# A change to a kernel

A Trainium2 kernel in Tile for eight cores. Each change is traced through the code before it is run; then its result is given, and at the end why.

## The inputs

From the reference program:

~~~python
kernel_name = 'mk_seq_preln_d1_jaxref_r4_123956'
~~~

The reference program's inputs, by name, type and shape, before any split over the cores:

~~~text
L0_attn_hidden_states: bfloat16 [2, 2048, 256]
L0_attn_Wq: bfloat16 [256, 256]
L0_attn_bq: bfloat16 [256]
L0_attn_Wqa: bfloat16 [256, 16]
L0_attn_bqa: bfloat16 [16]
L0_attn_Wk: bfloat16 [256, 256]
L0_attn_bk: bfloat16 [256]
L0_attn_Wka: bfloat16 [256, 16]
L0_attn_bka: bfloat16 [16]
L0_attn_Wt: bfloat16 [256, 256]
L0_attn_bt: bfloat16 [256]
L0_ffn_norm_weight: bfloat16 [256]
L0_ffn_router_w: bfloat16 [8, 256]
L0_ffn_sw1: bfloat16 [256, 1024]
L0_ffn_sb1: bfloat16 [1024]
L0_ffn_sw2: bfloat16 [1024, 256]
L0_ffn_sb2: bfloat16 [256]
L0_ffn_ew1: bfloat16 [8, 256, 1024]
L0_ffn_eb1: bfloat16 [8, 1024]
L0_ffn_ew2: bfloat16 [8, 1024, 256]
L0_ffn_eb2: bfloat16 [8, 256]
~~~

## The kernel

This version passes the check below.

~~~python
from contextlib import ExitStack
from concourse import mybir
from concourse.replica_groups import get_cc_xor_peer_info
import concourse.bass as bass
bf = mybir.dt.bfloat16
f32 = mybir.dt.float32
i16 = mybir.dt.int16
i32 = mybir.dt.int32
u32 = mybir.dt.uint32
ALU = mybir.AluOpType
ACT = mybir.ActivationFunctionType
AX = mybir.AxisListType
ENG = mybir.EngineType
def input_shard_spec():
    return {"L0_attn_hidden_states": ("core_a", ("core_b", "hbm"), None)}
def kernel(tc, ins, outs):
    nc = tc.nc
    out = outs[0]
    G = [list(range(8))]
    V, S, P, T = nc.vector, nc.scalar, nc.gpsimd, nc.tensor
    pid = V.partition_id()
    b4 = V.snap((pid // 4) * 4, min_val=0, max_val=4)
    b4s = S.snap((S.partition_id() // 4) * 4, min_val=0, max_val=4)
    x_in = ins["L0_attn_hidden_states"]
    def after(late, early):
        tc.add_manual_dep(late.ins, early.ins.name,
                          mybir.DependencyInfo(mybir.DependencyClass.Sync, mybir.DependencyReason.DATA), reason="pace")
    with ExitStack() as es:
        cp = es.enter_context(tc.sbuf_pool(name="const", bufs=1))
        wp = es.enter_context(tc.sbuf_pool(name="wts", bufs=1))
        sp = es.enter_context(tc.sbuf_pool(name="work", bufs=1))
        pacc = es.enter_context(tc.psum_pool(name="pacc", bufs=1))
        pmm = es.enter_context(tc.psum_pool(name="pmm", bufs=1))
        psm = es.enter_context(tc.psum_pool(name="psm", bufs=1))
        es.enter_context(tc.manual_schedule(engines={ENG.PE, ENG.SP, ENG.DVE, ENG.Activation, ENG.Pool}))
        turn = {"mm": 0, "sm": 0, "g": 0, "xga": 0}
        def ring(pool, shape, dt, name, n):
            turn[name] += 1
            return pool.tile(shape, dt, name=name, tag=f"{name}{turn[name] % n}")
        def mm(shape, dt=f32):
            return ring(pmm, shape, dt, "mm", 4)
        def sm(shape, dt=f32):
            return ring(psm, shape, dt, "sm", 2)
        def wt(name, shape):
            return wp.tile(shape, bf, name=name)
        bj = cp.tile([128, 10], f32, name="bj")
        V.memset(bj[:], 0.0)
        V.tensor_copy(bj[:, 8:9], bj[:, bass.ds(b4, 1)])
        kd = "(k p) n -> p k n"
        xb = sp.tile([128, 4, 256], bf, name="xb")
        xsrc = x_in[0].rearrange("(p a) d -> p a d", a=4)
        Wq, Wk, Wt_ = wt("Wq", [128, 2, 256]), wt("Wk", [128, 2, 256]), wt("Wt", [128, 2, 256])
        Wqa, Wka = wt("Wqa", [128, 2, 16]), wt("Wka", [128, 2, 16])
        nc.sync.dma_start(out=xb[:, 0:2], in_=xsrc[:, 0:2])
        nc.scalar.dma_start(out=Wq[:], in_=ins["L0_attn_Wq"][:, :].rearrange(kd, p=128))
        nc.sync.dma_start(out=xb[:, 2:4], in_=xsrc[:, 2:4])
        nc.scalar.dma_start(out=Wqa[:], in_=ins["L0_attn_Wqa"][:, :].rearrange(kd, p=128))
        nc.sync.dma_start(out=Wk[:], in_=ins["L0_attn_Wk"][:, :].rearrange(kd, p=128))
        vecs = wt("vecs", [128, 4, 2])
        nc.sync.dma_start(out=Wka[:], in_=ins["L0_attn_Wka"][:, :].rearrange(kd, p=128))
        for i, n in enumerate(("L0_attn_bq", "L0_attn_bk", "L0_ffn_norm_weight", "L0_attn_bt")):
            nc.sync.dma_start(out=vecs[:, i], in_=ins[n][:].rearrange("(k p) -> p k", p=128))
        nc.sync.dma_start(out=Wt_[:], in_=ins["L0_attn_Wt"][:, :].rearrange(kd, p=128))
        rw, rows = wt("rw", [8, 256]), wt("rows", [128, 256])
        P.memset(rows[:], 0.0)
        nc.sync.dma_start(out=rw[:], in_=ins["L0_ffn_router_w"][:, :])
        for i, n in enumerate(("L0_attn_bq", "L0_attn_bt")):
            nc.sync.dma_start(out=rows[i:i + 1, :], in_=ins[n][:].unsqueeze(0))
        sb1, eb1, eb2, sb2 = wt("sb1", [8, 128]), wt("eb1", [64, 128]), wt("eb2", [8, 256]), wt("sb2", [128, 256])
        sw1, sw2 = wt("sw1", [128, 2, 1024]), wt("sw2", [128, 8, 256])
        w2r = "(m p) n -> p m n"
        early = wp.tile([128, 4, 2048], bf, name="ew_early", tag="ew_early")
        ew1 = [early[:, 2 * e].rearrange("p (k n) -> p k n", k=2) for e in range(2)]
        ew2 = [early[:, 2 * e + 1].rearrange("p (m n) -> p m n", m=8) for e in range(2)]
        ew1 += [wt(f"ew1_{e}", [128, 2, 1024])[:] for e in range(2, 8)]
        ew2 += [wt(f"ew2_{e}", [128, 8, 256])[:] for e in range(2, 8)]
        def load_big(t, src, gate):
            after(nc.sync.dma_start(out=t, in_=src), gate)
        def load_expert(e, which, gate):
            if which == 1:
                load_big(ew1[e], ins["L0_ffn_ew1"][e].rearrange(kd, p=128), gate)
            else:
                load_big(ew2[e], ins["L0_ffn_ew2"][e].rearrange(w2r, m=8), gate)
        onesb = cp.tile([128, 128], bf, name="onesb")
        P.memset(onesb[:], 1.0)
        identb = cp.tile([128, 128], bf, name="identb")
        P.affine_select(out=identb[:], in_=onesb[:], compare_op=ALU.is_equal, fill=0.0, base=0,
                        pattern=[[-1, 128]], channel_multiplier=1)
        cneg = cp.tile([128, 256], bf, name="cneg")
        P.memset(cneg[:], -1.0 / 256.0)
        Cm = cp.tile([128, 2, 256], bf, name="Cm")
        P.affine_select(out=Cm[:], in_=cneg[:].unsqueeze(1).to_broadcast([128, 2, 256]), compare_op=ALU.not_equal,
                        fill=255.0 / 256.0, base=0, pattern=[[128, 2], [-1, 256]], channel_multiplier=1)
        expo = cp.tile([128, 4], f32, name="expo")
        P.memset(expo[:], -0.5)
        mone = cp.tile([128, 4], f32, name="mone")
        P.memset(mone[:], -1.0)
        onesf = cp.tile([128, 128], f32, name="onesf")
        P.memset(onesf[:], 1.0)
        warm = cp.tile([128, 1], f32, name="warm")
        S.activation(warm[:], onesb[:, 0:1], ACT.Exp)
        S.copy(bj[:, 9:10], bj[:, bass.ds(b4s, 1)])
        st = sp.tile([128, 4, 6], f32, name="st")
        mv = sp.tile([128, 4, 2], f32, name="mv")
        rs1 = sp.tile([128, 4], f32, name="rs1")
        xT = sp.tile([128, 2, 512], bf, name="xT")
        def tr_w(W):
            pt = mm([128, 2, 256], bf)
            for ki in range(2):
                for ko in range(2):
                    T.transpose(pt[:, ko, ki * 128:(ki + 1) * 128], W[:, ki, ko * 128:(ko + 1) * 128], identb[:])
            return pt
        def center(W, transposed):
            pt = mm([128, 2, 256])
            for j in range(2):
                for k in range(2):
                    if transposed:
                        T.matmul(pt[:, j], lhsT=W[:, k, j * 128:(j + 1) * 128], rhs=Cm[:, k], start=(k == 0), stop=(k == 1))
                    else:
                        T.matmul(pt[:, j], lhsT=Cm[:, k, j * 128:(j + 1) * 128], rhs=W[:, k], start=(k == 0), stop=(k == 1))
            return pt
        def wtile(name):
            return wp.tile([128, 2, 256], bf, name=name)
        def proj(Wc, a, pt):
            for k in range(2):
                T.matmul(pt[:], lhsT=xT[:, k, a * 128:(a + 1) * 128], rhs=Wc[:, k], start=(k == 0), stop=(k == 1))
        def stats(a):
            V.bn_stats(out=st[:, a], in_=xb[:, a])
            V.bn_aggr(out=mv[:, a], in_=st[:, a])
        def xT_half(h):
            pt = mm([128, 2, 256], bf)
            for a in range(2):
                for k in range(2):
                    T.transpose(pt[:, k, a * 128:(a + 1) * 128], xb[:, 2 * h + a, k * 128:(k + 1) * 128], identb[:])
            return pt
        def warm_pe(n):
            pt = mm([128, 128])
            for _ in range(n):
                T.matmul(pt[:], lhsT=onesb[:], rhs=onesb[:], start=True, stop=True)
        warm_pe(17)
        p0 = xT_half(0)
        S.copy(xT[:, :, 0:256], p0[:])
        pWqT = center(Wq, True)
        WqTc = wtile("WqTc")
        S.copy(WqTc[:], pWqT[:])
        p1 = xT_half(1)
        ve1 = sp.tile([128, 4], f32, name="ve1")
        def bn(a):
            V.bn_stats(out=st[:, a], in_=xb[:, a])
        def ag(a):
            V.bn_aggr(out=mv[:, a], in_=st[:, a])
        def rstd(h):
            sl = slice(2 * h, 2 * h + 2)
            V.tensor_scalar(out=ve1[:, sl], in0=mv[:, sl, 1], scalar1=1e-5, scalar2=None, op0=ALU.add)
            P.tensor_tensor(out=rs1[:, sl], in0=ve1[:, sl], in1=expo[:, sl], op=ALU.pow)
        bn(0)
        bn(1)
        ag(0)
        ag(1)
        bn(2)
        rstd(0)
        bn(3)
        ag(2)
        ag(3)
        rstd(1)
        V.tensor_copy(xT[:, :, 256:512], p1[:])
        hm0 = cp.tile([128, 2, 16], f32, name="hm0")
        hm = cp.tile([128, 2, 16], f32, name="hm")
        P.affine_select(out=hm0[:], in_=onesf[:, :32].rearrange("p (k h) -> p k h", k=2), compare_op=ALU.is_ge, fill=0.0, base=0,
                        pattern=[[128, 2], [-16, 16]], channel_multiplier=1)
        P.affine_select(out=hm[:], in_=hm0[:], compare_op=ALU.is_ge, fill=0.0, base=15,
                        pattern=[[-128, 2], [16, 16]], channel_multiplier=-1)
        warm_pe(3)
        pf = sm([128, 2, 16])
        for ki in range(2):
            for ko in range(2):
                T.matmul(pf[:, ki], lhsT=WqTc[:, ko, ki * 128:(ki + 1) * 128], rhs=Wqa[:, ko], start=(ko == 0), stop=(ko == 1))
        Wqq = sp.tile([128, 2, 16], bf, name="Wqq")
        V.tensor_scalar(out=Wqq[:], in0=pf[:], scalar1=0.25, scalar2=None, op0=ALU.mult)
        Wqc = wtile("Wqc")
        def center_rows(j):
            pt = mm([128, 256])
            for k in range(2):
                T.matmul(pt[:], lhsT=Cm[:, k, j * 128:(j + 1) * 128], rhs=Wq[:, k], start=(k == 0), stop=(k == 1))
            S.copy(Wqc[:, j], pt[:])
        center_rows(0)
        triu = cp.tile([128, 128], bf, name="triu")
        P.affine_select(out=triu[:], in_=onesb[:], compare_op=ALU.is_gt, fill=0.0, base=0,
                        pattern=[[1, 128]], channel_multiplier=-1)
        iot = cp.tile([128, 256], i16, name="iot")
        P.iota(iot[:], pattern=[[1, 256]], base=0, channel_multiplier=0)
        reset = cp.tile([128, 4, 9], f32, name="reset")
        P.memset(reset[:], 1.0)
        P.memset(reset[:, :, 0:1], 0.0)
        mask9 = cp.tile([128, 4, 9], bf, name="mask9")
        P.memset(mask9[:], 0.0)
        mask = mask9[:, :, 1:9]
        xt = [sp.tile([128, 2, 512], bf, name=f"xt{a}") for a in range(4)]
        for a in range(4):
            P.memset(xt[a][:, :, 256:512], 0.0)
        io8 = cp.tile([128, 8, 8], f32, name="io8")
        P.iota(io8[:], pattern=[[0, 8], [1, 8]], base=0, channel_multiplier=0, allow_small_or_imprecise_dtypes=True)
        def score_mm(LT, W):
            ps = sm([128, 4, 16])
            for a in range(4):
                for k in range(2):
                    T.matmul(ps[:, a], lhsT=LT[:, k, a * 128:(a + 1) * 128], rhs=W[:, k], start=(k == 0), stop=(k == 1))
            return ps
        def b4h(ap):
            return ap.unsqueeze(1).to_broadcast([128, 4, 16])
        def soft_max(ps, tag, fill1, fill2, fill3):
            sc = sp.tile([128, 4, 16], f32, name="sc" + tag)
            V.tensor_tensor(out=sc[:], in0=ps[:], in1=rs1[:].unsqueeze(2).to_broadcast([128, 4, 16]), op=ALU.mult)
            m16 = sp.tile([128, 16], bf, name="m16" + tag)
            V.tensor_reduce(out=m16[:], in_=sc[:].rearrange("p a h -> p h a"), axis=AX.X, op=ALU.max)
            pT = sm([16, 128], bf)
            T.transpose(pT[:], m16[:], identb[:])
            fill1()
            nm = sp.tile([16, 1], bf, name="nm" + tag)
            V.tensor_reduce(out=nm[:], in_=pT[:], axis=AX.X, op=ALU.max, negate=True)
            pa = sm([128, 2, 3, 16])
            T.matmul(pa[:, :, 2], lhsT=nm[:].to_broadcast([16, 128]), rhs=identb[:16, :16].unsqueeze(1).to_broadcast([16, 2, 16]), start=True, stop=True)
            fill2()
            d = sp.tile([128, 4, 16], f32, name="d" + tag)
            V.tensor_tensor(out=d[:], in0=sc[:], in1=b4h(pa[:, 0, 2]), op=ALU.add)
            E = sp.tile([128, 4, 16], bf, name="E" + tag)
            S.activation(E[:], d[:], ACT.Exp)
            fill3()
            return E, pa
        def pool_send(E, pa, tok, tag):
            for j in range(2):
                for a in range(4):
                    T.matmul(pa[:, j, 0], lhsT=tok[:, a, j * 128:(j + 1) * 128], rhs=E[:, a], start=(a == 0), stop=(a == 3))
            for a in range(4):
                T.matmul(pa[:, :, 1], lhsT=onesb[:], rhs=E[:, a].unsqueeze(1).to_broadcast([128, 2, 16]), start=(a == 0), stop=(a == 3))
            t = sp.tile([128, 2, 3, 16], f32, name="t" + tag)
            V.tensor_tensor(out=t[:], in0=pa[:], in1=hm[:].unsqueeze(2).to_broadcast([128, 2, 3, 16]), op=ALU.mult)
            pay = sp.tile([128, 6], f32, name="pay" + tag)
            V.tensor_reduce(out=pay[:], in_=t[:].rearrange("p k j h -> p (k j) h"), axis=AX.X, op=ALU.add)
            al = sp.tile([128, 8, 6], f32, name="al" + tag)
            with tc.collective(replica_groups=G, shared_outs=[al[:]], sems=1) as cc:
                (recv,) = cc.sems
                inc = cc.remote_dma_broadcast_einops(al[:], pay[:], remote_sem=recv, repeat="R p f -> S p R f")
                cc.wait_inc(recv, inc, acquire=[al[:]])
            return al
        def combine(al, tag):
            my = al[:, bass.ds(b4, 4), :].rearrange("p r (k j) -> p r k j", k=2)
            my_s = al[:, bass.ds(b4s, 4), :].rearrange("p r (k j) -> p r k j", k=2)
            M = sp.tile([128, 2], f32, name="M" + tag)
            first = V.tensor_reduce(out=M[:], in_=my[:, :, :, 2].rearrange("p r k -> p k r"), axis=AX.X, op=ALU.min)
            F2 = sp.tile([128, 4, 2], f32, name="F2" + tag)
            for k in range(2):
                S.activation(F2[:, :, k], my_s[:, :, k, 2], ACT.Exp, scale=-1.0, bias=M[:, k:k + 1])
            W = sp.tile([128, 4, 2, 2], f32, name="W" + tag)
            V.tensor_tensor(out=W[:], in0=my[:, :, :, 0:2], in1=F2[:].unsqueeze(3).to_broadcast([128, 4, 2, 2]), op=ALU.mult)
            R = sp.tile([128, 2, 2], f32, name="R" + tag)
            V.tensor_reduce(out=R[:], in_=W[:].rearrange("p r k j -> p k j r"), axis=AX.X, op=ALU.add)
            ri = sp.tile([128, 2], f32, name="ri" + tag)
            V.reciprocal(ri[:], R[:, :, 1])
            return R[:, :, 0], ri, first
        Qt = sp.tile([128, 4, 256], bf, name="Qt")
        Kt = sp.tile([128, 4, 256], bf, name="Kt")
        Wkc = wtile("Wkc")
        def evac_tok(eng, dst, a, pt):
            if eng is S:
                S.activation(dst[:, a], pt[:], ACT.Copy, scale=rs1[:, a:a + 1])
            else:
                V.tensor_scalar(out=dst[:, a], in0=pt[:], scalar1=rs1[:, a:a + 1], scalar2=None, op0=ALU.mult)
        ps = score_mm(xT, Wqq)
        center_rows(1)
        def tok_tile(Wc, dst, a, eng):
            pt = mm([128, 256])
            proj(Wc, a, pt)
            return lambda: evac_tok(eng, dst, a, pt)
        late = []
        def fq1():
            tok_tile(Wqc, Qt, 0, S)()
            tok_tile(Wqc, Qt, 1, S)()
        def fq2():
            late.append(tok_tile(Wqc, Qt, 2, V))
            late.append(tok_tile(Wqc, Qt, 3, S))
            late.append(center(Wk, False))
        def fq3():
            late[0]()
            late[1]()
            S.copy(Wkc[:], late[2][:])
        Eq, paq = soft_max(ps, "q", fq1, fq2, fq3)
        alq = pool_send(Eq, paq, Qt, "q")
        vecf = cp.tile([128, 4, 2], f32, name="vecf")
        V.tensor_copy(vecf[:], vecs[:])
        bqb = sp.tile([128, 2, 128], bf, name="bqb")
        btb = sp.tile([128, 2, 128], bf, name="btb")
        for k in range(2):
            P.tensor_scalar(out=bqb[:, k], in0=onesb[:], scalar1=vecf[:, 0, k:k + 1], scalar2=None, op0=ALU.mult)
            P.tensor_scalar(out=btb[:, k], in0=onesb[:], scalar1=vecf[:, 3, k:k + 1], scalar2=None, op0=ALU.mult)
        Wka25 = sp.tile([128, 2, 16], f32, name="Wka25")
        V.tensor_scalar(out=Wka25[:], in0=Wka[:], scalar1=0.25, scalar2=None, op0=ALU.mult)
        Wkab = sp.tile([128, 2, 16], f32, name="Wkab")
        V.tensor_tensor(out=Wkab[:], in0=Wka25[:], in1=vecf[:, 0].unsqueeze(2).to_broadcast([128, 2, 16]), op=ALU.mult)
        kT = sp.tile([128, 2, 512], bf, name="kT")
        pkT = []
        for j in range(2):
            pt = mm([128, 512])
            for k in range(2):
                T.matmul(pt[:], lhsT=Wkc[:, k, j * 128:(j + 1) * 128], rhs=xT[:, k], start=(k == 0), stop=(k == 1))
            pkT.append(pt)
        S.copy(kT[:, 0], pkT[0][:])
        num1, ri1, g1 = combine(alq, "q")
        S.copy(kT[:, 1], pkT[1][:])
        after(nc.sync.dma_start(out=sb1[:], in_=ins["L0_ffn_sb1"][:].rearrange("(m p) -> m p", m=8)), g1)
        after(nc.sync.dma_start(out=eb2[:], in_=ins["L0_ffn_eb2"][:, :]), g1)
        load_big(sw1[:], ins["L0_ffn_sw1"][:, :].rearrange(kd, p=128), g1)
        load_big(sw2[:], ins["L0_ffn_sw2"][:, :].rearrange(w2r, m=8), g1)
        Wa = sp.tile([128, 2, 16], bf, name="Wa")
        Wan = sp.tile([128, 2, 16], f32, name="Wan")
        V.tensor_tensor(out=Wan[:], in0=Wka25[:], in1=num1.unsqueeze(2).to_broadcast([128, 2, 16]), op=ALU.mult)
        for k in range(2):
            V.scalar_tensor_tensor(out=Wa[:, k], in0=Wan[:, k], scalar=ri1[:, k:k + 1], in1=Wkab[:, k], op0=ALU.mult, op1=ALU.add)
        for a in range(4):
            tok_tile(Wkc, Kt, a, S)()
        qT = sp.tile([128, 2, 512], bf, name="qT")
        def q_transposed(k):
            pt = mm([128, 512], bf)
            for a in range(4):
                T.transpose(pt[:, a * 128:(a + 1) * 128], Qt[:, a, k * 128:(k + 1) * 128], identb[:])
            S.activation(qT[:, k], pt[:], ACT.Identity, bias=vecf[:, 0, k:k + 1])
        warm_pe(3)
        ps = score_mm(kT, Wa)
        q_transposed(0)
        pq = sp.tile([128, 2], f32, name="pq")
        pr1 = sp.tile([128, 2], f32, name="pr1")
        V.tensor_tensor(out=pr1[:], in0=num1, in1=ri1[:], op=ALU.mult)
        bkq = sp.tile([128, 2], f32, name="bkq")
        x1p = [pacc.tile([128, 2, 256], f32, name=f"x1p{h}") for h in range(2)]
        def x1(a):
            return x1p[a % 2][:, a // 2]
        def acc_mm(a, lhsT, rhs, start=False, stop=False):
            T.matmul(x1(a), lhsT=lhsT, rhs=rhs, start=start, stop=stop, skip_group_check=True)
        q_transposed(1)
        def fk1():
            for a in (0, 1):
                acc_mm(a, identb[:], xb[:, a], start=(a < 2))
        def fk2():
            for a in (2, 3):
                acc_mm(a, identb[:], xb[:, a], start=(a < 2))
            acc_mm(0, identb[:], Qt[:, 0])
        def fk3():
            V.tensor_tensor(out=pq[:], in0=pr1[:], in1=vecf[:, 0], op=ALU.add)
            V.tensor_tensor(out=bkq[:], in0=pq[:], in1=vecf[:, 1], op=ALU.mult)
        Ek, pak = soft_max(ps, "k", fk1, fk2, fk3)
        alk = pool_send(Ek, pak, Kt, "k")
        sb1f = cp.tile([128, 8], f32, name="sb1f")
        eoS = []
        for i in range(2):
            t = sp.tile([128, 2, 512], bf, name=f"eoS{i}")
            P.memset(t[:], 0.0)
            eoS.append(t)
        WqT, WtT = wtile("WqT"), wtile("WtT")
        p = tr_w(Wt_)
        S.copy(WtT[:], p[:])
        prw = sm([128, 3, 8], bf)
        for k in range(2):
            T.transpose(prw[:, k], rw[:, k * 128:(k + 1) * 128], identb[:8, :8])
        T.transpose(prw[:, 2], sb1[:], identb[:8, :8])
        Rf = sp.tile([128, 2, 8], f32, name="Rf")
        V.tensor_tensor(out=Rf[:], in0=prw[:, 0:2], in1=vecf[:, 2].unsqueeze(2).to_broadcast([128, 2, 8]), op=ALU.mult)
        def split(dst, src):
            V.tensor_copy(dst[:, :, 0:8], src)
            V.tensor_tensor(out=dst[:, :, 8:16], in0=src, in1=dst[:, :, 0:8], op=ALU.subtract)
        RH = sp.tile([128, 2, 16], bf, name="RH")
        split(RH, Rf[:])
        S.copy(sb1f[:], prw[:, 2])
        for a in range(4):
            if a:
                acc_mm(a, identb[:], Qt[:, a])
            acc_mm(a, onesb[:], rows[:])
        p = tr_w(Wq)
        def hl_mm(dst, l0, l1, W):
            for i, (k, o) in enumerate(((0, 0), (1, 0), (0, 8), (1, 8))):
                T.matmul(dst, lhsT=(l0, l1)[k], rhs=W[:, k, o:o + 8], start=(i == 0), stop=(i == 3))
        pwr = sm([128, 2, 8])
        for j in range(2):
            hl_mm(pwr[:, j], WtT[:, 0, j * 128:(j + 1) * 128], WtT[:, 1, j * 128:(j + 1) * 128], RH)
        def s48(name):
            return sp.tile([128, 4, 8], f32, name=name)
        def s4(name):
            return sp.tile([128, 4], f32, name=name)
        def bc(ap):
            return ap.unsqueeze(2).to_broadcast([128, 4, 8])
        def be(ap):
            return ap.unsqueeze(1).to_broadcast([128, 4, 8])
        pb = sm([128, 6, 8])
        for a in range(4):
            sl = slice(a * 128, (a + 1) * 128)
            hl_mm(pb[:, a], xT[:, 0, sl], xT[:, 1, sl], RH)
        hl_mm(pb[:, 4], onesb[:], onesb[:], RH)
        hl_mm(pb[:, 5], btb[:, 0], btb[:, 1], RH)
        warm_pe(10)
        num2, ri2, g2 = combine(alk, "k")
        S.copy(WqT[:], p[:])
        load_expert(0, 1, g2)
        after(nc.sync.dma_start(out=eb1[:], in_=ins["L0_ffn_eb1"][:, :].rearrange("e (m p) -> (e m) p", m=8)), g2)
        after(nc.sync.dma_start(out=sb2[:], in_=ins["L0_ffn_sb2"][:].unsqueeze(0).to_broadcast([128, 256])), g2)
        load_expert(0, 2, g2)
        for e in range(1, 8):
            load_expert(e, 1, g2)
            load_expert(e, 2, g2)
        WtR = sp.tile([128, 2, 8], f32, name="WtR")
        S.copy(WtR[:], pwr[:])
        pr = sp.tile([128, 4, 8], f32, name="pr")
        S.activation(pr[:, 0], WtR[:, 0], ACT.Sigmoid)
        pk = sp.tile([128, 2], f32, name="pk")
        un = sp.tile([128, 2], f32, name="un")
        V.tensor_tensor(out=un[:], in0=num2, in1=pq[:], op=ALU.mult)
        for k in range(2):
            V.scalar_tensor_tensor(out=pk[:, k:k + 1], in0=un[:, k:k + 1], scalar=ri2[:, k:k + 1], in1=bkq[:, k:k + 1], op0=ALU.mult, op1=ALU.add)
        Wts = sp.tile([128, 2, 256], bf, name="Wts")
        for k in range(2):
            V.tensor_scalar(out=Wts[:, k], in0=Wt_[:, k], scalar1=pk[:, k:k + 1], scalar2=None, op0=ALU.mult)
        RHm = sp.tile([128, 2, 8], f32, name="RHm")
        for k in range(2):
            V.scalar_tensor_tensor(out=RHm[:, k], in0=WtR[:, k], scalar=pk[:, k:k + 1], in1=Rf[:, k], op0=ALU.mult, op1=ALU.add)
        RM = sp.tile([128, 2, 16], bf, name="RM")
        for a in (0, 2, 1, 3):
            for k in range(2):
                acc_mm(a, qT[:, k, a * 128:(a + 1) * 128], Wts[:, k], stop=(k == 1))
        warm_pe(11)
        st2 = sp.tile([128, 4, 6], f32, name="st2")
        mv2 = [sp.tile([128, 2, 2], f32, name=f"mv2{h}") for h in range(2)]
        ve2 = [sp.tile([128, 2], f32, name=f"ve2{h}") for h in range(2)]
        fr2 = [sp.tile([128, 2], f32, name=f"fr2{h}") for h in range(2)]
        fr, mean = s4("fr"), s4("mean")
        xc = [sp.tile([128, 256], bf, name=f"xc{a}") for a in range(4)]
        dg = [sp.tile([128, 128], bf, name=f"dg{a}") for a in range(4)]
        hh = [sp.tile([128, 256], bf, name=f"hh{a}") for a in range(4)]
        nT = [[sp.tile([128, 256], bf, name=f"nT{k}{h}") for h in range(2)] for k in range(2)]
        def bn2(a):
            V.bn_stats(out=st2[:, a], in_=x1(a))
        def ag2(a):
            V.bn_aggr(out=mv2[a % 2][:, a // 2], in_=st2[:, a])
        def var_done(h):
            V.tensor_scalar(out=ve2[h][:], in0=mv2[h][:, :, 1], scalar1=1.0 + 1e-8, scalar2=1e-13, op0=ALU.mult, op1=ALU.add)
            P.tensor_tensor(out=fr2[h][:], in0=ve2[h][:], in1=expo[:, 0:2], op=ALU.pow)
        def minus(eng, a):
            mean_a = mv2[a % 2][:, a // 2, 0:1]
            if eng is S:
                S.activation(xc[a][:], x1(a), ACT.Identity, scale=-1.0, bias=mean_a)
            else:
                V.tensor_scalar(out=xc[a][:], in0=x1(a), scalar1=mean_a, scalar2=-1.0, op0=ALU.subtract, op1=ALU.mult)
        def diag(a):
            V.tensor_scalar(out=dg[a][:], in0=identb[:], scalar1=fr2[a % 2][:, a // 2:a // 2 + 1], scalar2=-1.0, op0=ALU.mult, op1=ALU.mult)
        csb = sp.tile([128, 2, 8], f32, name="csb")
        V.tensor_copy(RM[:, :, 0:8], RHm[:])
        V.tensor_copy(csb[:], pb[:, 4:6])
        V.tensor_tensor(out=RM[:, :, 8:16], in0=RHm[:], in1=RM[:, :, 0:8], op=ALU.subtract)
        bn2(0)
        bn2(2)
        ag2(0)
        ag2(2)
        minus(S, 0)
        bn2(1)
        var_done(0)
        minus(S, 2)
        S.copy(mean[:, 0::2], mv2[0][:, :, 0])
        bn2(3)
        ag2(1)
        ag2(3)
        S.copy(mean[:, 1::2], mv2[1][:, :, 0])
        minus(S, 1)
        minus(S, 3)
        var_done(1)
        pg_ = sm([128, 3, 8])
        for j in range(2):
            hl_mm(pg_[:, j], WqT[:, 0, j * 128:(j + 1) * 128], WqT[:, 1, j * 128:(j + 1) * 128], RM)
        hl_mm(pg_[:, 2], bqb[:, 0], bqb[:, 1], RM)
        warm_pe(11)
        GM = sp.tile([128, 2, 16], bf, name="GM")
        base, lm2 = s48("base"), s48("lm2")
        V.tensor_copy(GM[:, :, 0:8], pg_[:, 0:2])
        V.tensor_tensor(out=base[:], in0=pb[:, 0:4], in1=be(csb[:, 1]), op=ALU.add)
        V.tensor_tensor(out=GM[:, :, 8:16], in0=pg_[:, 0:2], in1=GM[:, :, 0:8], op=ALU.subtract)
        diag(0)
        diag(2)
        V.tensor_tensor(out=lm2[:], in0=be(csb[:, 0]), in1=bc(mean[:]), op=ALU.mult)
        V.tensor_tensor(out=base[:], in0=base[:], in1=be(pg_[:, 2]), op=ALU.add)
        diag(1)
        diag(3)
        A_, B_ = s4("A_"), s4("B_")
        for h in range(2):
            P.tensor_copy(fr[:, h::2], fr2[h][:])
        P.tensor_tensor(out=A_[:], in0=fr[:], in1=rs1[:], op=ALU.mult)
        P.tensor_tensor(out=B_[:], in0=A_[:], in1=mv[:, :, 0], op=ALU.mult)
        for a in range(4):
            P.tensor_scalar(out=hh[a][:], in0=xc[a][:], scalar1=fr[:, a:a + 1], scalar2=-1.0, op0=ALU.mult, op1=ALU.mult)
        pl = sm([128, 5, 8])
        hl_mm(pl[:, 4], onesb[:], onesb[:], GM)
        for a in range(4):
            sl = slice(a * 128, (a + 1) * 128)
            hl_mm(pl[:, a], xT[:, 0, sl], xT[:, 1, sl], GM)
        def nT_half(h):
            pts = []
            for k in range(2):
                pt = mm([128, 2, 128])
                for i in range(2):
                    a = 2 * i + h
                    T.matmul(pt[:, i], lhsT=xc[a][:, k * 128:(k + 1) * 128], rhs=dg[a][:], start=True, stop=True)
                pts.append(pt)
            dst = [nT[k][h][:].rearrange("p (i f) -> p i f", i=2) for k in range(2)]
            V.tensor_scalar(out=dst[0], in0=pts[0][:], scalar1=vecf[:, 2, 0:1], scalar2=None, op0=ALU.mult)
            S.activation(dst[1], pts[1][:], ACT.Copy, scale=vecf[:, 2, 1:2])
        nT_half(0)
        nT_half(1)
        lg, lgm, t1 = s48("lg"), s48("lgm"), s48("t1")
        V.tensor_tensor(out=lm2[:], in0=base[:], in1=lm2[:], op=ALU.subtract)
        V.tensor_tensor(out=t1[:], in0=pl[:, 0:4], in1=bc(A_[:]), op=ALU.mult)
        V.tensor_tensor(out=lm2[:], in0=lm2[:], in1=bc(fr[:]), op=ALU.mult)
        V.tensor_tensor(out=lgm[:], in0=be(pl[:, 4]), in1=bc(B_[:]), op=ALU.mult)
        V.tensor_tensor(out=t1[:], in0=t1[:], in1=lm2[:], op=ALU.add)
        V.tensor_tensor(out=lg[:], in0=t1[:], in1=lgm[:], op=ALU.subtract)
        gsh = sp.tile([128, 8, 512], bf, name="gsh")
        ph = {}
        def shared1_half(m, h):
            if h == 0:
                ph[m] = mm([128, 2, 2, 128])
            for k in range(2):
                T.matmul(ph[m][:, h], lhsT=sw1[:, k, m * 128:(m + 1) * 128], rhs=nT[k][h][:], start=(k == 0), stop=(k == 1))
        def shared1_out(m):
            S.activation(gsh[:, m].rearrange("p (i h f) -> p h i f", i=2, h=2), ph[m][:], ACT.Relu, bias=sb1f[:, m:m + 1])
        def shared1(m):
            for h in range(2):
                shared1_half(m, h)
            shared1_out(m)
        def shared_mm(a, m):
            acc_mm(a, gsh[:, m, a * 128:(a + 1) * 128], sw2[:, m])
        for m, h in ((0, 0), (1, 0), (0, 1), (1, 1)):
            shared1_half(m, h)
        S.activation(pr[:], lg[:], ACT.Sigmoid)
        shared1_out(0)
        shared1_out(1)
        shared1(2)
        shared1(3)
        shared1(4)
        shared_mm(0, 0)
        shared_mm(0, 1)
        mx8 = s48("mx8")
        ix8 = sp.tile([128, 4, 8], u32, name="ix8")
        for a in range(4):
            V.max(out=mx8[:, a], in_=pr[:, a])
        for a in range(4):
            V.max_index(out=ix8[:, a], in_max=mx8[:, a], in_values=pr[:, a])
        oh = sp.tile([128, 4, 2, 8], f32, name="oh")
        V.tensor_tensor(out=oh[:], in0=io8[:].rearrange("p (a t) e -> p a t e", a=4),
                        in1=ix8[:, :, 0:2].unsqueeze(3).to_broadcast([128, 4, 2, 8]), op=ALU.is_equal)
        V.tensor_tensor(out=mask, in0=oh[:, :, 0], in1=oh[:, :, 1], op=ALU.add)
        before = sp.tile([128, 4, 9], bf, name="before")
        V.tensor_tensor_scan(out=before[:].rearrange("p a e -> p (a e)"), data0=reset[:].rearrange("p a e -> p (a e)"),
                             data1=mask9[:].rearrange("p a e -> p (a e)"), initial=0.0, op0=ALU.mult, op1=ALU.add)
        eb2T = sp.tile([128, 2, 8], f32, name="eb2T")
        prk = sm([128, 13, 8])
        T.matmul(prk[:, 0:4], lhsT=triu[:], rhs=mask, start=True, stop=False)
        T.matmul(prk[:, 0:4], lhsT=onesb[:], rhs=before[:, :, 0:8], start=False, stop=True)
        T.matmul(prk[:, 4:8], lhsT=onesb[:], rhs=before[:, :, 0:8], start=True, stop=True)
        for j in range(4):
            T.matmul(prk[:, 9 + j:13], lhsT=onesb[:], rhs=mask[:, 0:4 - j], start=(j == 0), stop=(j == 3), skip_group_check=True)
        shared1(5)
        pe2 = sm([128, 10, 8], bf)
        for k in range(2):
            T.transpose(pe2[:, k], eb2[:, k * 128:(k + 1) * 128], identb[:8, :8])
        T.transpose(pe2[:, 2:10], eb1[:], identb[:64, :64])
        rest = iter([(a, m) for m in range(8) for a in range(4) if (a or m > 1) and (a < 3 or m < 6)] + [(3, 6), (3, 7)])
        def fill(n):
            for _ in range(n):
                shared_mm(*next(rest))
        fill(5)
        ci = sp.tile([1, 8], i32, name="ci")
        oi = sp.tile([1, 8, 8], i32, name="oi")
        gp = sp.tile([128, 4, 2, 8], f32, name="gp")
        pos = sp.tile([128, 4, 2], f32, name="pos")
        V.tensor_tensor(out=gp[:], in0=prk[:, 0:4].unsqueeze(2).to_broadcast([128, 4, 2, 8]), in1=oh[:], op=ALU.mult)
        V.tensor_copy(oi[:, :, 2:8:2], prk[0:1, 9:12].rearrange("p a e -> p e a"))
        V.tensor_scalar(out=ci[:], in0=prk[0:1, 12], scalar1=1.0, scalar2=512.0, op0=ALU.max, op1=ALU.min)
        V.tensor_reduce(out=pos[:], in_=gp[:], axis=AX.X, op=ALU.add)
        V.tensor_copy(oi[:, :, 1:7:2], prk[0:1, 5:8].rearrange("p a e -> p e a"))
        V.tensor_copy(oi[:, :, 0:1], prk[0:1, 4:5].rearrange("p a e -> p e a"))
        why = "counts are clamped to 1..512; offsets are prefix sums of a tile's 256 picks or an expert's 512"
        def loads(ap, engines, top):
            return nc.values_load_multi_w_load_instructions(ap, engines=engines, min_val=0, max_val=top,
                                                            skip_runtime_bounds_check_because=why)[1]
        sh = {}
        def shapes(nm, eng, n_e):
            sh[nm] = [eng.shape_register(e) for e in range(8)]
            for q in range(2):
                eng.move_shape(sh[nm][4 * q:4 * q + 4], [[(1, n_e[e])] for e in range(4 * q, 4 * q + 4)])
        def dyn(nm, e, ap):
            return ap.shape_from_register(sh[nm][e])
        offs = {"V": {}, "P": {}, "S": {}}
        eng_of = {"V": ENG.DVE, "P": ENG.Pool, "S": ENG.Activation}
        def offsets(nm, e):
            n = (8 if e == 7 else 5) if nm == "V" else 7
            offs[nm][e] = loads(oi[0:1, e, 0:n], [eng_of[nm]], 384)
        pick = [[sp.tile([128, 256], bf, name=f"pick{a}{i}") for i in range(2)] for a in range(4)]
        def first_pick(eng, a):
            eng.tensor_scalar(out=pick[a][0][:], in0=iot[:], scalar1=pos[:, a, 0:1], scalar2=None, op0=ALU.is_equal)
        for a in (2, 3):
            first_pick(P, a)
        for a in range(4):
            if a < 2:
                first_pick(V, a)
            V.scalar_tensor_tensor(out=pick[a][1][:], in0=iot[:], scalar=pos[:, a, 1:2], in1=pick[a][0][:], op0=ALU.is_equal, op1=ALU.add)
            if a == 1:
                V.tensor_scalar(out=oi[:, :, 7], in0=prk[0:1, 12], scalar1=1.0, scalar2=384.0, op0=ALU.max, op1=ALU.min)
        for e in range(2):
            offsets("P", e)
        xga, gs, po = {}, {}, {}
        def seg_in(nm, e, a):
            return slice(0, 128) if a == 0 else bass.ds(offs[nm][e][2 * a], 128)
        def seg_tile(nm, e, a):
            return bass.ds(offs[nm][e][max(2 * a - 1, 0)], 128)
        def copy_in(nm, e, a):
            if a == 0:
                xga[e] = ring(sp, [128, 2, 512], bf, "xga", 3)
            (V if nm == "V" else P).tensor_copy(xga[e][:, :, seg_in(nm, e, a)], xt[a][:, :, seg_tile(nm, e, a)])
        for a in range(4):
            pg = [mm([128, 256]), (sm if a == 2 else mm)([128, 256])]
            for k in range(2):
                T.matmul(pg[k][:], lhsT=hh[a][:, k * 128:(k + 1) * 128], rhs=pick[a][1][:], start=True, stop=True)
            for k in range(2):
                if k == 0 or a < 1:
                    S.activation(xt[a][:, k, 0:256], pg[k][:], ACT.Copy, scale=vecf[:, 2, k:k + 1])
                else:
                    V.tensor_scalar(out=xt[a][:, k, 0:256], in0=pg[k][:], scalar1=vecf[:, 2, k:k + 1], scalar2=None, op0=ALU.mult)
            copy_in("P", 0, a)
            fill((3, 1, 2, 0)[a])
        shared1(6)
        shared1(7)
        fill(3)
        shapes("S", S, loads(ci[0:1, :], [ENG.Activation], 512))
        shapes("T", T, loads(ci[0:1, :], [ENG.PE], 512))
        eb1f = cp.tile([128, 8, 8], f32, name="eb1f")
        V.tensor_copy(eb1f[:], pe2[:, 2:10])
        shapes("V", V, loads(ci[0:1, :], [ENG.DVE], 512))
        V.tensor_copy(eb2T[:], pe2[:, 0:2])
        for a in range(4):
            copy_in("P", 1, a)
        den = s4("den")
        wgt = []
        Sm = [sp.tile([128, 2, 128], bf, name=f"Sm{a}") for a in range(4)]
        wsl = sp.tile([128, 4, 2], f32, name="wsl")
        def pick_weights():
            P.tensor_tensor(out=den[:], in0=mx8[:, :, 0], in1=mx8[:, :, 1], op=ALU.add)
            P.tensor_scalar(out=den[:], in0=den[:], scalar1=1e-6, scalar2=None, op0=ALU.add)
            P.tensor_tensor(out=den[:], in0=den[:], in1=mone[:], op=ALU.pow)
            wd = s4("wd")
            P.tensor_tensor(out=wd[:], in0=mx8[:, :, 0], in1=mx8[:, :, 1], op=ALU.subtract)
            for i, src in enumerate((wd[:], mx8[:, :, 1])):
                w_ = sp.tile([128, 4], bf, name=f"w{i}")
                P.tensor_tensor(out=w_[:], in0=src, in1=den[:], op=ALU.mult)
                wgt.append(w_)
        def slot_weights():
            pt = sm([128, 4, 2])
            for a in range(4):
                for j in range(2):
                    for i in range(2):
                        T.matmul(pt[:, a, j:j + 1], lhsT=pick[a][i][:, j * 128:(j + 1) * 128], rhs=wgt[i][:, a:a + 1], start=(i == 0), stop=(i == 1))
            V.tensor_copy(wsl[:], pt[:])
        def sm_block(a):
            pt = mm([128, 2, 128])
            for j in range(2):
                T.matmul(pt[:, j], lhsT=pick[a][1][:, j * 128:(j + 1) * 128], rhs=identb[:], start=True, stop=True)
            S.copy(Sm[a][:], pt[:])
        eoT = [sp.tile([128, 2, 512], bf, name=f"eoT{a}") for a in range(4)]
        def copy_out(nm, e, a):
            (V if nm == "V" else P).tensor_copy(eoT[a][:, :, seg_tile(nm, e, a)], eoS[e % 2][:, :, seg_in(nm, e, a)])
        def up(e, m):
            if m == 0:
                gs[e] = ring(sp, [128, 8, 512], bf, "g", 2)
            ph = mm([128, 512])
            for k in range(2):
                T.matmul(dyn("T", e, ph[:]), lhsT=ew1[e][:, k, m * 128:(m + 1) * 128], rhs=dyn("T", e, xga[e][:, k]), start=(k == 0), stop=(k == 1))
            if m % 2 == 0:
                S.activation(dyn("S", e, gs[e][:, m]), dyn("S", e, ph[:]), ACT.Relu, bias=eb1f[:, e, m:m + 1])
            else:
                V.tensor_scalar(out=dyn("V", e, gs[e][:, m]), in0=dyn("V", e, ph[:]), scalar1=eb1f[:, e, m:m + 1], scalar2=0.0, op0=ALU.add, op1=ALU.max)
        def down(e, ms):
            if ms[0] == 0 and e < 7:
                po[e] = [sm([128, 512]) for k in range(2)]
            for k in range(2):
                for m in ms:
                    T.matmul(dyn("T", e, po[e][k][:]), lhsT=ew2[e][:, m, k * 128:(k + 1) * 128], rhs=dyn("T", e, gs[e][:, m]), start=(m == 0), stop=(m == 7))
        def down_out(e):
            S.activation(dyn("S", e, eoS[e % 2][:, 0]), dyn("S", e, po[e][0][:]), ACT.Identity, bias=eb2T[:, 0, e:e + 1])
            V.tensor_scalar(out=dyn("V", e, eoS[e % 2][:, 1]), in0=dyn("V", e, po[e][1][:]), scalar1=eb2T[:, 1, e:e + 1], scalar2=None, op0=ALU.add)
        offsets("V", 2)
        for e in range(8):
            for m in range(8):
                if e == 7 and m == 6:
                    po[7] = [mm([128, 512]) for k in range(2)]
                    for k in range(2):
                        V.memset(po[7][k][:, bass.ds(offs["V"][7][7], 128)], 0.0)
                up(e, m)
                if e == 0 and m or e in (1, 2, 3, 4, 5) and m == 0:
                    fill(1)
                if e:
                    ms = ((), (), (), (0, 1), (2,), (3,), (4, 5), (6, 7))[m]
                    if ms:
                        down(e - 1, ms)
                if m == 0 and e + 2 < 8:
                    offsets("P", e + 2)
                if m == 4 and 2 <= e <= 5:
                    sm_block(e - 2)
                if m % 2 and e + 2 < 8:
                    copy_in("VVVP"[m // 2], e + 2, m // 2)
                if m == 3 and e + 3 < 8:
                    offsets("V", e + 3)
                if m == 5 and e == 6:
                    offsets("S", 7)
            if e == 0:
                pick_weights()
            else:
                down_out(e - 1)
                for a in range(4):
                    copy_out("P", e - 1, a)
        down(7, range(8))
        slot_weights()
        fill(2)
        of = out[:].flatten_outer_dims().rearrange("(r p a) d -> p r a d", r=8, p=128)
        order = (0, 1, 2, 3)
        obs, eo, pts = {}, {}, {}
        def last_out(a):
            S.activation(eoT[a][:, 0, seg_tile("S", 7, a)], po[7][0][:, seg_in("S", 7, a)], ACT.Identity, bias=eb2T[:, 0, 7:8])
            V.tensor_scalar(out=eoT[a][:, 1, seg_tile("V", 7, a)], in0=po[7][1][:, seg_in("V", 7, a)], scalar1=eb2T[:, 1, 7:8], scalar2=None, op0=ALU.add)
        def back(a):
            pts[a] = [(sm if a in (0, 3) else mm)([128, 256], bf) for j in range(2)]
            eo[a] = sp.tile([128, 2, 256], bf, name=f"eo{a}")
            for j in range(2):
                for k in range(2):
                    T.transpose(pts[a][j][:, k * 128:(k + 1) * 128], eoT[a][:, k, j * 128:(j + 1) * 128], identb[:])
            V.tensor_scalar(out=eo[a][:, 0], in0=pts[a][0][:], scalar1=wsl[:, a, 0:1], scalar2=None, op0=ALU.mult)
            S.activation(eo[a][:, 1], pts[a][1][:], ACT.Copy, scale=wsl[:, a, 1:2])
        def final(a):
            for j in range(2):
                acc_mm(a, Sm[a][:, j], eo[a][:, j], stop=(j == 1))
            obs[a] = sp.tile([128, 256], bf, name=f"ob{a}")
            V.tensor_tensor(out=obs[a][:], in0=x1(a), in1=sb2[:], op=ALU.add)
        turn["mm"] += 2
        last_out(0)
        last_out(1)
        back(0)
        last_out(2)
        last_out(3)
        back(1)
        for a in order:
            final(a)
            if a == 0:
                fill(2)
            if a < 2:
                back(a + 2)
        assert next(rest, None) is None
        ev = wp.tile([128, 4, 7, 256], bf, name="ev", tag="ew_early")
        parts = [(0, slice(0, 64)), (0, slice(64, 128))] + [(a, slice(0, 128)) for a in (1, 2, 3)]
        with tc.collective(replica_groups=G, shared_outs=[ev[:]], sems=5) as cc:
            for arm in tc.SwitchCoreId([ENG.Pool, ENG.SP, ENG.Activation]):
                r = arm.logical % 8
                node, first = arm.node_id_4, arm.logical % 128 - r
                if r == 0:
                    n = sum(get_cc_xor_peer_info(first + q, q, node_id_4=node).peer_dma_mask.bit_count() for q in range(1, 8))
                    cc.wait_entry_barrier(synchronizes=[ev[:]])
                    for a in order:
                        (nc.sync if a < 2 else nc.scalar).dma_start(out=of[:, 0, a], in_=obs[a][:])
                    for i, (a, ps_) in enumerate(parts):
                        cc.wait_inc(cc.sems[i], n, acquire=[ev[ps_, a]])
                        nc.sync.dma_start(out=of[ps_, 1:8, a], in_=ev[ps_, a])
                else:
                    to = get_cc_xor_peer_info(first + r, r, node_id_4=node)
                    for i, (a, ps_) in enumerate(parts):
                        cc.remote_dma(ev[ps_, a, r - 1], obs[a][ps_], remote_sem=cc.sems[i], pid=to.peer_pid,
                                      routing_id=to.peer_routing_id, dma_engine_mask=to.peer_dma_mask)
~~~

## The check

Each version is built for the chip and then run in the instruction-level simulator with its race detector on. The run must end, and the outputs must be finite and agree with the reference within bounds. A version can fail by a data race, a semaphore race, a deadlock, NaN or inf, wrong values, a read of memory that it has not written, or a refusal by the build. The simulator fills memory that was never written with NaN and refuses most reads of bytes that still belong to an earlier tile. Tile gives a tile its slot at its first write; tiles of one tag take their slots in the order in which the code first writes them, while other ready work may be reordered; a deadlock over slots is found when the kernel is built.

## Change 1, to the kernel above

~~~diff
--- before.py
+++ after.py
@@ -571,7 +571,7 @@
         def fill(n):
             for _ in range(n):
                 shared_mm(*next(rest))
-        fill(5)
+        fill(6)
         ci = sp.tile([1, 8], i32, name="ci")
         oi = sp.tile([1, 8, 8], i32, name="oi")
         gp = sp.tile([128, 4, 2, 8], f32, name="gp")
@@ -630,10 +630,10 @@
                 else:
                     V.tensor_scalar(out=xt[a][:, k, 0:256], in0=pg[k][:], scalar1=vecf[:, 2, k:k + 1], scalar2=None, op0=ALU.mult)
             copy_in("P", 0, a)
-            fill((3, 1, 2, 0)[a])
+            fill((3, 2, 1, 0)[a])
         shared1(6)
         shared1(7)
-        fill(3)
+        fill(4)
         shapes("S", S, loads(ci[0:1, :], [ENG.Activation], 512))
         shapes("T", T, loads(ci[0:1, :], [ENG.PE], 512))
         eb1f = cp.tile([128, 8, 8], f32, name="eb1f")
@@ -671,12 +671,14 @@
         eoT = [sp.tile([128, 2, 512], bf, name=f"eoT{a}") for a in range(4)]
         def copy_out(nm, e, a):
             (V if nm == "V" else P).tensor_copy(eoT[a][:, :, seg_tile(nm, e, a)], eoS[e % 2][:, :, seg_in(nm, e, a)])
-        def up(e, m):
+        def up_mm(e, m):
             if m == 0:
                 gs[e] = ring(sp, [128, 8, 512], bf, "g", 2)
             ph = mm([128, 512])
             for k in range(2):
                 T.matmul(dyn("T", e, ph[:]), lhsT=ew1[e][:, k, m * 128:(m + 1) * 128], rhs=dyn("T", e, xga[e][:, k]), start=(k == 0), stop=(k == 1))
+            return ph
+        def up_out(e, m, ph):
             if m % 2 == 0:
                 S.activation(dyn("S", e, gs[e][:, m]), dyn("S", e, ph[:]), ACT.Relu, bias=eb1f[:, e, m:m + 1])
             else:
@@ -693,12 +695,13 @@
         offsets("V", 2)
         for e in range(8):
             for m in range(8):
-                if e == 7 and m == 6:
+                ph = up_mm(e, m)
+                if e == 7 and m == 7:
                     po[7] = [mm([128, 512]) for k in range(2)]
                     for k in range(2):
                         V.memset(po[7][k][:, bass.ds(offs["V"][7][7], 128)], 0.0)
-                up(e, m)
-                if e == 0 and m or e in (1, 2, 3, 4, 5) and m == 0:
+                up_out(e, m, ph)
+                if e == 0 and m or e in (1, 2, 3) and m == 0:
                     fill(1)
                 if e:
                     ms = ((), (), (), (0, 1), (2,), (3,), (4, 5), (6, 7))[m]
@@ -729,33 +732,44 @@
         def last_out(a):
             S.activation(eoT[a][:, 0, seg_tile("S", 7, a)], po[7][0][:, seg_in("S", 7, a)], ACT.Identity, bias=eb2T[:, 0, 7:8])
             V.tensor_scalar(out=eoT[a][:, 1, seg_tile("V", 7, a)], in0=po[7][1][:, seg_in("V", 7, a)], scalar1=eb2T[:, 1, 7:8], scalar2=None, op0=ALU.add)
-        def back(a):
+        def back_mm(a):
             pts[a] = [(sm if a in (0, 3) else mm)([128, 256], bf) for j in range(2)]
-            eo[a] = sp.tile([128, 2, 256], bf, name=f"eo{a}")
             for j in range(2):
                 for k in range(2):
                     T.transpose(pts[a][j][:, k * 128:(k + 1) * 128], eoT[a][:, k, j * 128:(j + 1) * 128], identb[:])
-            V.tensor_scalar(out=eo[a][:, 0], in0=pts[a][0][:], scalar1=wsl[:, a, 0:1], scalar2=None, op0=ALU.mult)
-            S.activation(eo[a][:, 1], pts[a][1][:], ACT.Copy, scale=wsl[:, a, 1:2])
-        def final(a):
+        def back_out(a):
+            eo[a] = sp.tile([128, 2, 256], bf, name=f"eo{a}")
+            S.activation(eo[a][:, 0], pts[a][0][:], ACT.Copy, scale=wsl[:, a, 0:1])
+            V.tensor_scalar(out=eo[a][:, 1], in0=pts[a][1][:], scalar1=wsl[:, a, 1:2], scalar2=None, op0=ALU.mult)
+        def final_mm(a):
             for j in range(2):
                 acc_mm(a, Sm[a][:, j], eo[a][:, j], stop=(j == 1))
+        def final_out(a):
             obs[a] = sp.tile([128, 256], bf, name=f"ob{a}")
             V.tensor_tensor(out=obs[a][:], in0=x1(a), in1=sb2[:], op=ALU.add)
         turn["mm"] += 2
         last_out(0)
         last_out(1)
-        back(0)
+        back_mm(0)
+        back_out(0)
         last_out(2)
+        back_mm(1)
+        final_mm(0)
+        final_out(0)
+        fill(2)
+        assert next(rest, None) is None
         last_out(3)
-        back(1)
-        for a in order:
-            final(a)
-            if a == 0:
-                fill(2)
-            if a < 2:
-                back(a + 2)
-        assert next(rest, None) is None
+        back_out(1)
+        back_mm(2)
+        final_mm(1)
+        back_out(2)
+        final_out(1)
+        back_mm(3)
+        final_mm(2)
+        back_out(3)
+        final_out(2)
+        final_mm(3)
+        final_out(3)
         ev = wp.tile([128, 4, 7, 256], bf, name="ev", tag="ew_early")
         parts = [(0, slice(0, 64)), (0, slice(64, 128))] + [(a, slice(0, 128)) for a in (1, 2, 3)]
         with tc.collective(replica_groups=G, shared_outs=[ev[:]], sems=5) as cc:
~~~

### Trace

1. Hunks in order.
 - `fill(5)` becomes `fill(6)`: shared-expert matmuls into `x1p0`/`x1p1`, reading `gsh` and `sw2`.
 - The per-tile fills become (3, 2, 1, 0), and the `fill(3)` after `shared1(7)` becomes `fill(4)`.
 - `up` is split into `up_mm` and `up_out`: the same ring allocation (`mm`, 4 tags; `g`, 2 tags) and the same operands.
 - In the expert loop, `po[7]` and its two memsets move from before `up(7,6)` to between `up_mm(7,7)` and `up_out(7,7)`. The one-block fill now runs for e in 1..3 at m = 0.
 - In the tail, `back` and `final` are split, the engines of the two `eo` halves are swapped, and the order is interleaved. `turn["mm"] += 2` is unchanged.

2. Do the fills still add up? `rest` holds 32 pairs, less (0,0), (0,1), (3,6) and (3,7), plus the last two again, which is 30. Before: 5+6+3+7+5+2+2 = 30. After: 6+6+4+7+3+2+2 = 30. The assert after the last `fill(2)` holds.

3. Does any fill read `gsh` before its write is issued?
 - The first six use m = 0 and 1; `shared1_out(0)` and `shared1_out(1)` come earlier.
 - The next six are the four of m = 2, then (0,3) and (1,3). `shared1` 2 to 4 are earlier.
 - The four after `shared1(7)` are (2,3), (3,3), (0,4) and (1,4).
 - The seven in e = 0 run to (0,6), the next three to (0,7), then `fill(2)` takes (1,7) and (2,7). The last pair is (3,6) and (3,7).
 - All eight `gsh` planes are written by then. Each a gets m = 0 to 7 once, so the sums are complete.

4. Are accumulators read early? `final_out(0)` reads `x1(0)` after `final_mm(0)`, and all of a = 0's fills precede it. The last fills add to a = 3, before `final_mm(3)`. `x1p0` holds a = 0 and 2, `x1p1` holds a = 1 and 3; `final_mm(2)` is a later write to the bank `final_out(0)` reads, a dependence Tile tracks. No write to `x1p0` or `x1p1` sets a start flag in this stretch, so none of their written-bits are cleared.

5. The split of `up`. For m = 0, `up_mm` sets `gs[e]` before `up_out` uses it, and `ph` is passed through. The gate `m % 2` is unchanged. `offs["V"][7]` is loaded at e = 4, m = 3 (e + 3 = 7) with 8 values, so index 7 exists at the new memset. The two memsets of `po[7]`, each on 128 columns, are still before `down(7, range(8))`.

6. The swapped engines. ScalarE reads the bf16 PSUM tile with an fp32 per-partition `scale=wsl[...]` and writes SBUF; VectorE does the other half. The Trainium skill's PSUM page lets both engines read any dtype at element alignment. `wsl` is written in `slot_weights()`, before the tail. These operands are legal.

7. The `mm` ring has four tags chosen by `turn[name] % n`. Let `up(7,4)` take turn X. Nothing else takes `mm` in e = 7: `sm_block` runs only for e in 2..5, `po[6]` comes from `sm`, and `slot_weights` from `sm`.
 - Before: up4 = X, up5 = X+1, po0 = X+2, po1 = X+3, up6 = X+4, up7 = X+5.
 - After: up4 = X, up5 = X+1, up6 = X+2, up7 = X+3, po0 = X+4, po1 = X+5.
 Modulo 4, `po[7]` sat on X+2 and X+3 before. It now sits on X and X+1.

8. Can the memsets take those slots? Tags X and X+1 belonged to `up` m = 4 and m = 5, whose readers `up_out(7,4)` and `up_out(7,5)` are issued earlier. They free normally.

9. The tail allocates after `turn["mm"] += 2`, so turn X+5 becomes X+7. `back_mm(0)` uses `sm`, since a in (0, 3). `back_mm(1)` takes X+8 and X+9, which modulo 4 are X and X+1. In the old code these were the tags of up6 and up7, already read, so the skip of two avoided `po[7]`. In the new code they are the two tags of `po[7]` itself. The skip now lands on the tiles it used to step over.

10. Is `po[7]` finished when `back_mm(1)` first writes? Its readers are the four `last_out` calls: `in_=po[7][0][...]` on ScalarE and `in0=po[7][1][...]` on VectorE. The order is `last_out(2)`, `back_mm(1)`, `final_mm(0)`, `final_out(0)`, `fill(2)`, `last_out(3)`. So `last_out(3)` still reads `po[7]` after `back_mm(1)` in program text. A slot is released only when every accessor of the tile is done, and both `po[7]` tags have one slot (`bufs=1`). The transposes of `back_mm(1)` therefore wait for `last_out(3)`.

11. Could `last_out(3)` simply run while TensorE waits? Its inputs `po[7]`, offsets and `eb2T` are ready. Its ScalarE half follows `last_out(2)` on that queue, so it can run. Its VectorE half stands behind `final_out(0)`, whose `V.tensor_tensor(... in0=x1(a) ...)` needs `final_mm(0)`. On TensorE, `final_mm(0)` stands behind the transposes of `back_mm(1)`. `manual_schedule` names PE, DVE, Activation, SP and Pool, so these engines keep the written order. The skill's page on PSUM says VectorE's queue is strict FIFO, and the TensorE page says matmuls stay in program order; only weight loads are pulled ahead.

12. The cycle closes: `back_mm(1)` with j = 1 needs the slot of `po[7][1]`; that needs VectorE's `last_out(3)`; that is behind `final_out(0)`; that needs `final_mm(0)`; that is behind `back_mm(1)`. For j = 0 the slot of `po[7][0]` is freed by ScalarE's half, so the j = 1 write is the one that blocks. Could the slot instead be given early and the old data overwritten? Slot allocation waits for release, so a stall is what follows, rather than a stale read.

13. Remaining places. `back_mm(2)` takes X+10 and X+11, the tags of up6 and up7, already free. `back_mm(3)` uses `sm` after `back_out(0)` is issued. `obs` and the final sends keep their order. None of these adds an earlier fault.

14. Weighing: the fills, operands and offsets hold. The moved `po[7]` allocation together with the unchanged skip puts `back_mm(1)` on slots still needed by `last_out(3)`, and the new interleaving places `final_mm(0)` and `final_out(0)` between them. That loop exists on every run and does not depend on timing. The expected first failure is a slot deadlock, found when the kernel is built.

Verdict before the run: it deadlocks (chance of passing: 4 in 100).

### Result

The version deadlocked.

~~~text
concourse.bass_interp.DeadlockException: Deadlock detected!
Tile mm_1766 (needed by I-1769, InstMatmult from kernel.py::739) is waiting for a slot of tag 'mm3' of pool 'pmm' (bufs=1); all of that tag's slots are held by mm_1700.
If the tiles on a line above must be live at the same time, raise bufs= for their tag or give some of them another tag.
Core 0, ins I-1770, InstMatmult from kernel.py::739 deadlocked waiting for instruction I-1769, InstMatmult from kernel.py::739 to start in instruction I-1770
Core 0, ins I-1771, InstMatmult from kernel.py::338 deadlocked waiting for instruction I-1770, InstMatmult from kernel.py::739 to start in instruction I-1771
Core 0, ins I-1772, InstMatmult from kernel.py::338 deadlocked waiting for instruction I-1771, InstMatmult from kernel.py::338 to start in instruction I-1772
Core 0, ins I-1774, InstTensorTensor from kernel.py::749 deadlocked waiting for instruction I-1772, InstMatmult from kernel.py::338 to complete in instruction I-1774
Core 0, ins I-1775, InstMatmult from kernel.py::338 deadlocked waiting for instruction I-1772, InstMatmult from kernel.py::338 to start in instruction I-1775
Core 0, ins I-1778, InstTensorScalarPtr from kernel.py::734 deadlocked waiting for instruction I-1774, InstTensorTensor from kernel.py::749 to start in instruction I-1778
Core 0, ins I-1781, InstTensorScalarPtr from kernel.py::743 deadlocked waiting for instruction I-1769, InstMatmult from kernel.py::739 to complete in instruction I-1781
Core 0, ins I-1781, InstTensorScalarPtr from kernel.py::743 deadlocked waiting for instruction I-1770, InstMatmult from kernel.py::739 to complete in instruction I-1781
Core 0, ins I-1781, InstTensorScalarPtr from kernel.py::743 deadlocked waiting for in
~~~

## Trying a fix

Steps 9 to 12 found this. I-1769, a transpose of `back_mm(1)`, needs tag `mm3`, held by mm_1700, `po[7][1]`. I-1778 is VectorE's half of `last_out(3)`, behind `final_out(0)`, I-1774. The repair must drop `turn["mm"] += 2`, right only for the old allocation order.

~~~diff
--- before.py
+++ after.py
@@ -748,5 +748,4 @@
             obs[a] = sp.tile([128, 256], bf, name=f"ob{a}")
             V.tensor_tensor(out=obs[a][:], in0=x1(a), in1=sb2[:], op=ALU.add)
-        turn["mm"] += 2
         last_out(0)
         last_out(1)
~~~

`back_mm(1)` now takes X+6 and X+7, the tags of the last two `up_mm` tiles, already read. `back_mm(2)` takes X+8 and X+9, the tags of `po[7]`, but stands after every `last_out`. VectorE's last reader there needs only `final_mm(0)`, earlier on TensorE, so no cycle remains. Fill counts and the `sm` ring are unchanged. The remaining risk is a race or value fault that the deadlock hid; none shows in the code. Chance of passing: 92 in 100.

The patched version passed the check.

The patched version passes, so the slot cycle is gone and the check finds no second fault behind it; it was not run on a chip. The patch cures the fault and keeps every hunk. As in the kernel before the change, `back_mm(2)` must wait for the readers of `po[7]`. The forecast's "needs only `final_mm(0)`" is too narrow: `last_out(3)` also needs `down(7, range(8))`, likewise earlier on TensorE. The forecast's "must drop" is too strict: placing `last_out(3)` before `back_mm(1)`, as the old order did, would break this cycle as well, though that was not run. No hunk was tested alone.

## Why change 1 failed

The rule that decides the case is that a tag of `pmm` has one slot, held until every accessor of its tile is done; the one slot and its holder come from `bufs=1` and the message. Before the change two things protected these lines: the skip put `back(1)` on the tags of `up` 6 and 7, and all four `last_out` calls came before `back(1)`, so even a shared tag would have been freed. Change 1 took away both; the patch restores only the first.

On a chip. The build stops while the instructions are being ordered, so no program exists and nothing reaches a chip.

The trace in hindsight. Steps 7 and 9 to 12 decided it, and they hold. The message bears out step 12's point that only the j = 1 tile blocks: one tag is waited for, and the instruction waiting for both transposes is the VectorE half of `back_out(1)`. Step 11 rested on `manual_schedule` keeping the written order; the message's chain of starts agrees with it. The fill counts recount to 30 before and after, and the patched version keeps them.

To carry over. When an allocation from a modulo ring is moved, or a manual skip of the turn counter is kept beside such a move, recompute which tag every later tile takes. Then check that no reader of that tag's previous tile sits, on an in-order queue, behind work that depends on the new tile's write.
